# A change to a kernel

A Trainium2 kernel in Tile. Each change is traced through the code before it is run; then its result is given, and at the end why.

## The inputs

From the reference program:

~~~python
kernel_name = 'mk_seq_preln_d1_jaxref_r4_bfeaa9'
_drawn_inputs = setup_inputs
def setup_inputs(seed: int=0):
    np.random.seed(seed)
    _w = jnp.asarray
    def _L0_attn_setup():
        import jax, jax.numpy as jnp
        import numpy as np
        from jax import lax
        DIM = 256
        B, N = (4, 1024)
        def _rmsnorm(x, gamma):
            scale = jnp.asarray(x.shape[-1], x.dtype) ** 0.5
            norm = jnp.sqrt(jnp.sum(x * x, axis=-1, keepdims=True))
            return x / jnp.maximum(norm, 1e-12) * scale * gamma
        key = jax.random.key(seed)
        k1, k2 = jax.random.split(key)
        x = jax.random.normal(k1, (B, N, DIM), dtype=jnp.float32)
        w_qkva = jax.random.normal(k2, (3 * DIM, DIM), dtype=jnp.float32) * DIM ** (-0.5)
        gamma = jnp.ones((DIM,), dtype=jnp.float32)
        return {'x': x, 'w_qkva': w_qkva, 'gamma': gamma}
    _L0_attn_in = _L0_attn_setup()
    def _L0_ffn_setup():
        import jax, jax.numpy as jnp
        import numpy as np
        D_MODEL = 256
        HIDDEN = 1024
        NUM_ROUTED = 7
        TOP_K = 2
        def _swiglu(x_flat, wg, wu, wd):
            g = jnp.einsum('nd,edh->enh', x_flat, wg)
            u = jnp.einsum('nd,edh->enh', x_flat, wu)
            h = jax.nn.silu(g) * u
            return jnp.einsum('enh,ehd->end', h, wd)
        key = jax.random.key(seed)
        ks = jax.random.split(key, 8)
        s = 0.02
        return {'x': jax.random.normal(ks[0], (4, 512, D_MODEL), jnp.float32), 'router_w': jax.random.normal(ks[1], (NUM_ROUTED, D_MODEL), jnp.float32) * s, 'w_gate': jax.random.normal(ks[2], (NUM_ROUTED, D_MODEL, HIDDEN), jnp.float32) * s, 'w_up': jax.random.normal(ks[3], (NUM_ROUTED, D_MODEL, HIDDEN), jnp.float32) * s, 'w_down': jax.random.normal(ks[4], (NUM_ROUTED, HIDDEN, D_MODEL), jnp.float32) * s, 'sw_gate': jax.random.normal(ks[5], (1, D_MODEL, HIDDEN), jnp.float32) * s, 'sw_up': jax.random.normal(ks[6], (1, D_MODEL, HIDDEN), jnp.float32) * s, 'sw_down': jax.random.normal(ks[7], (1, HIDDEN, D_MODEL), jnp.float32) * s}
    _L0_ffn_in = _L0_ffn_setup()
    _d = {'L0_attn_x': _L0_attn_in['x'], 'L0_attn_w_qkva': _L0_attn_in['w_qkva'], 'L0_attn_gamma': _L0_attn_in['gamma'], 'L0_ffn_router_w': _L0_ffn_in['router_w'], 'L0_ffn_w_gate': _L0_ffn_in['w_gate'], 'L0_ffn_w_up': _L0_ffn_in['w_up'], 'L0_ffn_w_down': _L0_ffn_in['w_down'], 'L0_ffn_sw_gate': _L0_ffn_in['sw_gate'], 'L0_ffn_sw_up': _L0_ffn_in['sw_up'], 'L0_ffn_sw_down': _L0_ffn_in['sw_down']}
    _x0 = _d['L0_attn_x']
    _d['L0_attn_x'] = jax.random.normal(jax.random.fold_in(jax.random.key(seed), 1), (4, 1024, 256), dtype=_x0.dtype)
    del _x0
    return _d
def setup_inputs(seed=0):
    import zlib
    import numpy as np
    out = dict(_drawn_inputs(seed))
    spreads = {'L0_attn_gamma': (1.0, 0.2)}
    factors = {'L0_ffn_router_w': 4.691,
     'L0_ffn_w_gate': 3.991,
     'L0_ffn_w_up': 3.944,
     'L0_ffn_w_down': 3.948,
     'L0_ffn_sw_gate': 2.85,
     'L0_ffn_sw_up': 2.817,
     'L0_ffn_sw_down': 2.818}
    for name, (base, spread) in spreads.items():
        noise = np.random.default_rng([zlib.crc32(name.encode()), seed]).standard_normal(out[name].shape)
        drawn = base * np.exp(spread * noise) if base else spread * noise
        out[name] = jnp.asarray(drawn.astype(out[name].dtype))
    for name, factor in factors.items():
        out[name] = (out[name] * factor).astype(out[name].dtype)
    return out
~~~

## The kernel

This version passes the check below.

~~~python
from collections import deque
from contextlib import ExitStack
import concourse.bass as bass
import concourse.tile as tile
from concourse import mybir
from concourse.bass import ts
from concourse.masks import make_identity, make_upper_triangular
from concourse._compat import with_exitstack
FP = mybir.dt.float32
AF = mybir.ActivationFunctionType
ALU = mybir.AluOpType
AX = mybir.AxisListType
P = 128
LN_EPS = 1e-5
NORM2_MIN = 1e-24
@with_exitstack
def kernel_body(
    ctx: ExitStack,
    tc: tile.TileContext,
    x: bass.AP,
    w_qkva: bass.AP,
    gamma: bass.AP,
    router_w: bass.AP,
    w_gate: bass.AP,
    w_up: bass.AP,
    w_down: bass.AP,
    sw_gate: bass.AP,
    sw_up: bass.AP,
    sw_down: bass.AP,
    out: bass.AP,
):
    nc = tc.nc
    B, S, D = x.shape
    E, _, F = w_gate.shape
    ND = D // P
    NF = F // P
    NO = w_qkva.shape[0] // P
    TB = 512
    NT = TB // P
    BPB = S // TB
    NBLK = B * BPB
    NTILE = NBLK * NT
    EARLY = 5
    LAG = 4
    LA, NA = 512, 14
    LB, NB = 256, 5
    LC, NC = 128, 6
    NS = 1
    SLOTS = NA * LA + NB * LB + NC * LC
    NU = 2 * B * S // LC // 2
    places = [(b, j) for j in range(BPB) for b in range(B)]
    x_t = x.rearrange("b (j t p) d -> b j p t d", p=P, t=NT)
    out_t = out.rearrange("b (j t p) d -> b j p t d", p=P, t=NT)
    const = ctx.enter_context(tc.tile_pool(name="const", bufs=1))
    res = ctx.enter_context(tc.tile_pool(name="res", bufs=1))
    work = ctx.enter_context(tc.tile_pool(name="work", bufs=2))
    small = ctx.enter_context(tc.tile_pool(name="small", bufs=2))
    hp = ctx.enter_context(tc.tile_pool(name="hp", bufs=16))
    blk = ctx.enter_context(tc.tile_pool(name="blk", bufs=12))
    wp = ctx.enter_context(tc.tile_pool(name="wp", bufs=2))
    sp = ctx.enter_context(tc.tile_pool(name="sp", bufs=NF // 2))
    ps_mm = ctx.enter_context(tc.tile_pool(name="ps_mm", bufs=6, space=bass.MemoryType.PSUM))
    ps_o = ctx.enter_context(tc.tile_pool(name="ps_o", bufs=2, space=bass.MemoryType.PSUM))
    ordered = {mybir.EngineType.PE, mybir.EngineType.DVE, mybir.EngineType.Activation, mybir.EngineType.SP}
    ctx.enter_context(tc.manual_schedule(engines=ordered))
    xs = tc.dram_tile([SLOTS, D], FP, name="xs")
    ys = tc.dram_tile([SLOTS, D], FP, name="ys")
    FH = F // 2
    NP = NF // 2
    sums_of = tc.dram_tile([(E + 1) * NP, P, 4 * 2 * P], FP, name="sums_of")
    acc = [res.tile([P, NT, D], FP, tag=f"acc{s}", name=f"acc{s}") for s in range(NBLK)]
    xnT = [None] * NBLK
    full = [P, NTILE, E]
    oh = [res.tile(full, FP, tag=f"oh{k}", name=f"oh{k}") for k in range(2)]
    wt = [res.tile([P, NTILE], FP, tag=f"wt{k}", name=f"wt{k}") for k in range(2)]
    lg = res.tile(full, FP, tag="lg", name="lg")
    pre = res.tile(full, FP, tag="pre", name="pre")
    tot = res.tile([P, E, NTILE], FP, tag="tot", name="tot")
    mv2 = res.tile([P, NTILE, 2], FP, tag="mv2", name="mv2")
    roots = res.tile([P, NBLK + 2, 2 * NT], FP, tag="roots", name="roots")
    rstd = {}
    def load_x(s):
        b, j = places[s]
        nc.sync.dma_start(out=acc[s], in_=x_t[b, j])
    for t in range(NT):
        queue = nc.sync if t % 2 == 0 else nc.scalar
        queue.dma_start(out=acc[0][:, t, :], in_=x_t[0, 0][:, t, :])
    gam = const.tile([ND, P], FP, tag="gam", name="gam")
    nc.scalar.dma_start(out=gam, in_=gamma.rearrange("(c p) -> c p", p=P))
    wq = [blk.tile([P, NO // 2, D], FP, tag="blk", name=f"wq{k}") for k in range(2)]
    for k in range(2):
        nc.sync.dma_start(
            out=wq[k], in_=w_qkva.rearrange("(k o p) d -> k p o d", k=2, p=P)[k]
        )
    rw = work.tile([E, D], FP, tag="row", name="rw", bufs=8)
    nc.scalar.dma_start(out=rw, in_=router_w)
    for s in range(1, 4):
        load_x(s)
    def two_matrices(name, gate, up):
        t = wp.tile([P, 2, ND, F], FP, tag="wgu", name=f"wgu{name}")
        for k, w in enumerate((gate, up)):
            nc.sync.dma_start(out=t[:, k], in_=w.rearrange("(c p) f -> p c f", p=P))
        return t
    def third_matrix(name, down):
        t = wp.tile([P, NF, D], FP, tag="wd", name=f"wd{name}")
        nc.sync.dma_start(out=t, in_=down.rearrange("(c p) f -> p c f", p=P))
        return t
    shared = [two_matrices("_s", sw_gate[0], sw_up[0]), third_matrix("_s", sw_down[0])]
    for s in range(4, NBLK):
        load_x(s)
    ident = const.tile([P, P], FP, tag="ident", name="ident")
    make_identity(nc, ident)
    zero = const.tile([P, 1, D], FP, tag="zero", name="zero")
    nc.gpsimd.memset(zero, 0.0)
    zeros = nc.sync.dma_start(
        out=xs.rearrange("(p r) d -> p r d", p=P), in_=zero.to_broadcast([P, SLOTS // P, D])
    )
    nc.sync.dma_start(
        out=ys[SLOTS - (NC - NS) * LC :, :].rearrange("(p r) d -> p r d", p=P),
        in_=zero.to_broadcast([P, NC - NS, D]),
    )
    below = const.tile([P, P], FP, tag="below", name="below")
    make_upper_triangular(nc, below, val=1.0, diag=False)
    ones = const.tile([P, P], FP, tag="ones", name="ones")
    nc.gpsimd.memset(ones, 1.0)
    prio = const.tile([P, E], FP, tag="prio", name="prio")
    for e in range(E):
        nc.gpsimd.memset(prio[:, e : e + 1], float(E - e))
    step_i = const.tile([P, NU], mybir.dt.int32, tag="step_i", name="step_i")
    nc.gpsimd.iota(step_i, pattern=[[1, NU]], base=0, channel_multiplier=0)
    step = const.tile([P, NU], FP, tag="step", name="step")
    nc.gpsimd.tensor_copy(step, step_i)
    going = const.tile([P, E, NTILE], FP, tag="going", name="going")
    nc.gpsimd.memset(going, 1.0)
    nc.gpsimd.memset(going[:, :, 0:1], 0.0)
    def stats(s, mv, which):
        for t in range(NT):
            st = small.tile([P, 6], FP, tag="st", name=f"st{which}_{s}_{t}", bufs=4)
            nc.vector.bn_stats(st, acc[s][:, t, :])
            nc.vector.bn_aggr(mv[:, t, :], st)
    def normalized(s, t, mv, scale, which):
        xn = work.tile([P, D], FP, tag="row", name=f"xn{which}_{s}_{t}", bufs=8)
        nc.vector.tensor_scalar(
            xn, acc[s][:, t, :], mv[:, t, 0:1], scale[:, t : t + 1], ALU.subtract, ALU.mult
        )
        return xn
    def transposed(xn, s, which):
        dst = blk.tile([P, ND, TB], FP, tag="blk", name=f"T{which}_{s}")
        pts = [ps_mm.tile([P, TB], FP, tag="mm", name=f"pt{which}_{s}_{c}") for c in range(ND)]
        for t in range(NT):
            for c in range(ND):
                nc.tensor.transpose(pts[c][:, ts(t, P)], xn[t][:, ts(c, P)], ident)
        for c in range(ND):
            nc.scalar.copy(dst[:, c, :], pts[c])
        return dst
    xn1, hT, xn2, made, last = {}, {}, {}, {}, {}
    mv1 = {}
    def stats1(s):
        mv1[s] = small.tile([P, NT, 2], FP, tag="mv1", name=f"mv1_{s}", bufs=3)
        stats(s, mv1[s], 1)
    def norm(two, one):
        n = max(one - 2, 0) if one is not None else two
        root = roots[:, n if two is not None else NBLK + one]
        if two is not None:
            nc.vector.tensor_scalar_add(root[:, :NT], mv2[:, ts(two, NT), 1], LN_EPS)
        if one is not None:
            v = mv1[one][:, :, 1]
            nc.vector.tensor_scalar(root[:, NT:], v, LN_EPS, NORM2_MIN / D, ALU.add, ALU.mult)
            nc.vector.tensor_tensor(root[:, NT:], root[:, NT:], v, ALU.max)
        at = slice(0 if two is not None else NT, 2 * NT if one is not None else NT)
        nc.vector.reciprocal(root[:, at], root[:, at])
        nc.scalar.activation(root[:, at], root[:, at], AF.Sqrt)
        if two is not None:
            rstd[two] = root[:, :NT]
            mv = mv2[:, ts(two, NT), :]
            xn2[two] = [normalized(two, t, mv, rstd[two], 2) for t in range(NT)]
        if one is not None:
            xn1[one] = [normalized(one, t, mv1[one], root[:, NT:], 1) for t in range(NT)]
    def turn1(s):
        hT[s] = transposed(xn1.pop(s), s, 1)
    def qkva(s, c):
        b, j = places[s]
        ps = {}
        for k, part in ((2, "a"), (1, "kv"), (0, "q")):
            ps[part] = ps_mm.tile([P, TB], FP, tag="mm", name=f"{part}_{s}_{c}")
            for kc in range(ND):
                nc.tensor.matmul(
                    ps[part],
                    lhsT=wqT[:, kc, ts(k * ND + c, P)],
                    rhs=hT[s][:, kc, :],
                    start=(kc == 0),
                    stop=(kc == ND - 1),
                )
        a = hp.tile([P, TB], FP, tag="h", name=f"a_{s}_{c}")
        nc.scalar.activation(a, ps["a"], AF.Sigmoid)
        y = hp.tile([P, TB], FP, tag="h", name=f"y_{s}_{c}")
        nc.vector.tensor_tensor_scan(
            y, a, ps["kv"], 0.0 if j == 0 else last[b, c], ALU.mult, ALU.add
        )
        qy = hp.tile([P, TB], FP, tag="h", name=f"qy_{s}_{c}")
        nc.vector.tensor_mul(qy, ps["q"], y)
        if j + 1 < BPB:
            last[b, c] = const.tile([P, 1], FP, tag=f"last{b}_{c}", name=f"last{b}_{c}")
            nc.vector.tensor_copy(last[b, c], y[:, TB - 1 : TB])
        made[s, c] = qy
    def residual(s, c):
        qy = made.pop((s, c))
        pt = ps_o.tile([P, NT, P], FP, tag="o", name=f"pt_y{s}_{c}")
        for t in range(NT):
            nc.tensor.transpose(pt[:, t, :], qy[:, ts(t, P)], ident)
        nc.vector.tensor_add(acc[s][:, :, ts(c, P)], pt, acc[s][:, :, ts(c, P)])
    def stats2(s):
        stats(s, mv2[:, ts(s, NT), :], 2)
    def turn2(s):
        xnT[s] = transposed(xn2.pop(s), s, 2)
    def logits(s):
        pl = ps_o.tile([P, NT, E], FP, tag="o", name=f"pl_{s}")
        for t in range(NT):
            for c in range(ND):
                nc.tensor.matmul(
                    pl[:, t, :],
                    lhsT=xnT[s][:, c, ts(t, P)],
                    rhs=rwT[:, c, :],
                    start=(c == 0),
                    stop=(c == ND - 1),
                )
        nc.vector.tensor_copy(lg[:, ts(s, NT), :], pl)
    def weight_sums(e):
        w = shared[0] if e == E else two_matrices(f"_sum{e}", w_gate[e], w_up[e])
        kept = []
        for p in range(NP):
            t = sp.tile([P, 4, 2, P], FP, tag="s", name=f"s_sum{e}_{p}")
            lo, hi = ts(p, P), slice(FH + p * P, FH + (p + 1) * P)
            a11, a12 = w[:, :, 0, lo], w[:, :, 1, lo]
            a21, a22 = w[:, :, 0, hi], w[:, :, 1, hi]
            s1, s2, s3, s4 = (t[:, k] for k in range(4))
            nc.gpsimd.tensor_tensor(s1, a21, a22, ALU.add)
            nc.gpsimd.tensor_tensor(s3, a11, a21, ALU.subtract)
            nc.gpsimd.tensor_tensor(s2, s1, a11, ALU.subtract)
            nc.gpsimd.tensor_tensor(s4, a12, s2, ALU.subtract)
            nc.sync.dma_start(
                out=sums_of[e * NP + p], in_=t.rearrange("p k m f -> p (k m f)")
            )
            kept.append(t)
        return kept
    def route(g, first, n):
        at = slice(first, first + n)
        part = [P, n, E]
        prio_b = prio.unsqueeze(1).broadcast_to(part)
        def largest(logits, k):
            m = small.tile([P, n], FP, tag=f"m{k}", name=f"m{k}_{g}")
            nc.vector.tensor_reduce(m, logits, AX.X, ALU.max)
            hot = oh[k][:, at, :]
            nc.vector.tensor_tensor(hot, logits, m.unsqueeze(2).broadcast_to(part), ALU.is_equal)
            nc.vector.tensor_mul(hot, hot, prio_b)
            mp = small.tile([P, n], FP, tag=f"mp{k}", name=f"mp{k}_{g}")
            nc.vector.tensor_reduce(mp, hot, AX.X, ALU.max)
            nc.vector.tensor_tensor(hot, hot, mp.unsqueeze(2).broadcast_to(part), ALU.is_equal)
            return m, hot
        m1, oh1 = largest(lg[:, at, :], 0)
        rest = small.tile(part, FP, tag="rest", name=f"rest_{g}")
        nc.vector.scalar_tensor_tensor(rest, oh1, -3.0e38, lg[:, at, :], ALU.mult, ALU.add)
        yield
        m2, oh2 = largest(rest, 1)
        dm = small.tile([P, n], FP, tag="dm", name=f"dm_{g}")
        nc.vector.tensor_sub(dm, m1, m2)
        nc.scalar.activation(wt[0][:, at], dm, AF.Sigmoid)
        nc.scalar.activation(wt[1][:, at], dm, AF.Sigmoid, scale=-1.0)
        both = small.tile(part, FP, tag="both", name=f"both_{g}")
        nc.vector.tensor_add(both, oh1, oh2)
        yield
        yield
        for what, lhsT in (("pre", below), ("tot", ones)):
            ps = ps_o.tile(part, FP, tag="o", name=f"p{what}_{g}")
            nc.tensor.matmul(ps, lhsT=lhsT, rhs=both, start=True, stop=True)
            if what == "pre":
                nc.vector.tensor_copy(pre[:, at, :], ps)
            else:
                nc.vector.tensor_copy(tot[:, :, at].rearrange("p e t -> p t e"), ps)
    def row(name, shape=None):
        shape = shape or [P, E]
        if shape[0] == P and len(shape) == 3 and shape[1] * shape[2] > D // 4:
            return work.tile(shape, FP, tag="row", name=name, bufs=8)
        return small.tile(shape, FP, tag=name, name=name, bufs=1)
    def scan(name, src, keep, shape):
        flat = (lambda v: v.rearrange("p a b -> p (a b)")) if len(shape) == 3 else (lambda v: v)
        t = row(name, shape)
        nc.vector.tensor_tensor_scan(flat(t), flat(keep), flat(src), 0.0, ALU.mult, ALU.add)
        return t
    def over(name, n, size, first, k):
        bounds = row(f"{name}_b", [P, k])
        nc.vector.tensor_scalar(bounds, step[:, :k], float(size), float(first), ALU.mult, ALU.add)
        cmp = row(f"{name}_c", [P, E, k])
        nc.vector.tensor_tensor(
            cmp,
            n.unsqueeze(2).broadcast_to([P, E, k]),
            bounds.unsqueeze(1).broadcast_to([P, E, k]),
            ALU.is_gt,
        )
        r = row(name)
        nc.vector.tensor_reduce(r, cmp, AX.X, ALU.add)
        return r
    def owner(name, ends, k):
        cmp = row(f"{name}_c", [P, k, E])
        nc.vector.tensor_tensor(
            cmp,
            ends.unsqueeze(1).broadcast_to([P, k, E]),
            step[:, :k].unsqueeze(2).broadcast_to([P, k, E]),
            ALU.is_le,
        )
        r = row(name, [P, k])
        nc.vector.tensor_reduce(r, cmp, AX.X, ALU.add)
        nc.vector.tensor_scalar_min(r, r, float(E - 1))
        whole = small.tile([P, k], mybir.dt.int32, tag=f"{name}_i", name=f"{name}_i", bufs=1)
        nc.vector.tensor_copy(whole, r)
        return whole
    to, own = [], {}
    def places_of_tokens():
        upto = scan("upto", tot, going, [P, E, NTILE])
        count = row("count")
        nc.vector.tensor_copy(count, upto[:, :, NTILE - 1])
        c = over("c", count, LC, 0, NU)
        yield
        half_c = over("half_c", c, 2, 1, NU // 2)
        odd = row("odd")
        nc.vector.scalar_tensor_tensor(odd, half_c, -2.0, c, ALU.mult, ALU.add)
        nodd = row("nodd", [P, 1])
        nc.vector.tensor_reduce(nodd, odd, AX.X, ALU.add)
        nc.vector.tensor_scalar(nodd, nodd, E - 0.5, None, ALU.is_gt)
        nc.vector.tensor_add(c[:, E - 1 : E], c[:, E - 1 : E], nodd)
        yield
        def ends(name, v):
            e = scan(f"{name}_end", v, ones[:, :E], [P, E])
            s = row(f"{name}_start")
            nc.vector.tensor_sub(s, e, v)
            return s, e
        def granted(name, v, n, over=None):
            s, e = ends(f"{name}_want", v)
            if over is not None:
                nc.vector.tensor_scalar(s, s, over, None, ALU.add)
            g = row(name)
            nc.vector.tensor_scalar(g, s, -1.0, float(n), ALU.mult, ALU.add)
            nc.vector.tensor_scalar_max(g, g, 0.0)
            nc.vector.tensor_tensor(g, g, v, ALU.min)
            return g, e[:, E - 1 : E]
        fa = over("fa", c, 4, 3, NU // 4)
        three = row("three")
        nc.vector.scalar_tensor_tensor(three, fa, -4.0, c, ALU.mult, ALU.add)
        nc.vector.tensor_scalar(three, three, 2.5, None, ALU.is_gt)
        na, all_ = granted("na", fa, NA)
        more_, _ = granted("na3", three, NA, all_)
        nc.vector.tensor_add(na, na, more_)
        sa, ea = ends("na", na)
        left = row("left")
        nc.vector.scalar_tensor_tensor(left, na, -4.0, c, ALU.mult, ALU.add)
        nc.vector.tensor_scalar_max(left, left, 0.0)
        nb, _ = granted("nb", over("fb", left, 2, 1, NU // 2), NB)
        sb, eb = ends("nb", nb)
        yield
        last_ = row("last")
        nc.vector.scalar_tensor_tensor(last_, nb, -2.0, left, ALU.mult, ALU.add)
        sc, ec = ends("nc", last_)
        base = row("base")
        nc.vector.tensor_scalar_mul(base, sa, float(LA))
        bound = [row("bound0"), row("bound1")]
        nc.vector.tensor_scalar_mul(bound[0], na, float(LA))
        nc.vector.scalar_tensor_tensor(bound[1], nb, float(LB), bound[0], ALU.mult, ALU.add)
        shift = [row("shift0"), row("shift1")]
        at_b = row("at_b")
        nc.vector.tensor_scalar(at_b, sb, float(LB), float(NA * LA), ALU.mult, ALU.add)
        nc.vector.tensor_sub(at_b, at_b, bound[0])
        nc.vector.tensor_sub(shift[0], at_b, base)
        at_c = row("at_c")
        nc.vector.tensor_scalar(
            at_c, sc, float(LC), float(NA * LA + NB * LB), ALU.mult, ALU.add
        )
        nc.vector.tensor_sub(at_c, at_c, bound[1])
        nc.vector.tensor_sub(shift[1], at_c, at_b)
        yield
        def wide(v):
            return v.unsqueeze(1).broadcast_to(full)
        nc.vector.tensor_sub(upto, upto, tot)
        rank = row("rank", full)
        nc.vector.tensor_add(rank, pre, upto.rearrange("p e t -> p t e"))
        slot = row("slot", full)
        nc.vector.tensor_add(slot, rank, wide(base))
        for k in range(2):
            more = row("more", full)
            nc.vector.tensor_tensor(more, rank, wide(bound[k]), ALU.is_ge)
            nc.vector.tensor_mul(more, more, wide(shift[k]))
            nc.vector.tensor_add(slot, slot, more)
            if k == 0:
                yield
        for k in range(2):
            nc.vector.tensor_mul(oh[k], oh[k], slot)
            r = row(f"slot{k}", [P, NTILE])
            nc.vector.tensor_reduce(r, oh[k], AX.X, ALU.add)
            whole = res.tile([P, NTILE], mybir.dt.int32, tag=f"to{k}", name=f"to{k}")
            nc.vector.tensor_copy(whole, r)
            to.append(whole)
        yield
        own["a"] = owner("own_a", ea, NA)
        own["b"] = owner("own_b", eb, NB)
        own["c"] = owner("own_c", ec, NC)
        taken = small.tile([P, 1], mybir.dt.int32, tag="taken", name="taken", bufs=1)
        nc.vector.tensor_copy(taken, ec[:, E - 1 : E])
        own["taken"] = taken
    sent = []
    def behind(later, earlier):
        wait = mybir.DependencyInfo(mybir.DependencyClass.Sync, mybir.DependencyReason.DATA)
        tc.add_manual_dep(later.ins, earlier.ins.name, wait)
    def scatter(q):
        s, t = divmod(q, NT)
        xn = work.tile([P, D], FP, tag="row", name=f"xo_{q}", bufs=8)
        nc.vector.tensor_scalar(
            xn, acc[s][:, t, :], mv2[:, q, 0:1], rstd[s][:, t : t + 1], ALU.subtract, ALU.mult
        )
        for k in range(2):
            ins = nc.gpsimd.indirect_dma_start(
                out=xs,
                out_offset=bass.IndirectOffsetOnAxis(ap=to[k][:, q : q + 1], axis=0),
                in_=xn,
                in_offset=None,
            )
            tc.declare_no_dep(ins.ins, group="slots", reason="rows of different slots")
            tc.add_to_no_dep_group("slots", ins.ins)
            behind(ins, zeros)
            sent.append(ins)
        if t == NT - 1:
            scattered.add(s)
            sums_back(s)
    scattered, sums = set(), {}
    def sums_back(s):
        if s in scattered and s in sums:
            nc.vector.tensor_copy(acc[s], sums.pop(s))
    class Job:
        n = TB
        n_hidden, n_output = NF, NT
        turn_at = NF - 2
        out_after = range(NF)
        common = None
        def load_weights(self):
            pass
        def load_rows(self):
            pass
        def load_sums(self, p):
            pass
        def load_last(self):
            pass
        def turn(self):
            pass
        def end(self):
            pass
        def tile(self, pool, shape, tag, what):
            if self.common is None:
                return pool.tile(shape, FP, tag=tag, name=f"{what}{self.name}")
            if what not in self.common:
                self.common[what] = pool.tile(shape, FP, tag=tag, name=f"{what}_spare")
            return self.common[what]
        def hidden(self, f):
            n = self.n
            if f == 0:
                self.h = []
            ps = []
            for m, what in enumerate("gu"):
                ps.append(ps_mm.tile([P, TB], FP, tag="mm", name=f"{what}_{self.name}_{f}"))
                for c in range(ND):
                    nc.tensor.matmul(
                        ps[-1][:, :n],
                        lhsT=self.w[0][:, m, c, ts(f, P)],
                        rhs=self.x[:, c, :n],
                        start=(c == 0),
                        stop=(c == ND - 1),
                    )
            self.swiglu(*ps, f, n)
        def swiglu(self, pg, pu, f, n):
            sg = self.tile(hp, [P, TB], "h", f"sg{f}")
            nc.scalar.activation(sg[:, :n], pg[:, :n], AF.Silu)
            h = self.tile(hp, [P, TB], "h", f"h{f}")
            nc.vector.tensor_mul(h[:, :n], pu[:, :n], sg[:, :n])
            self.h.append(h)
        def output(self, t):
            po = ps_o.tile([P, D], FP, tag="o", name=f"o_{self.name}_{t}")
            for f in range(NF):
                nc.tensor.matmul(
                    po,
                    lhsT=self.h[f][:, ts(t, P)],
                    rhs=self.w[1][:, f, :],
                    start=(f == 0),
                    stop=(f == NF - 1),
                )
            self.take(po, t)
    class Shared(Job):
        def __init__(self, s):
            self.s, self.name, self.w = s, f"s{s}", shared
            if s == EARLY - 1:
                self.turn_at = self.n_hidden - 1
        x = property(lambda self: xnT[self.s])
        def swiglu(self, pg, pu, f, n):
            sg = hp.tile([P, TB], FP, tag="h", name=f"sg_{self.name}_{f}")
            nc.scalar.activation(sg, pg, AF.Sigmoid)
            nc.vector.tensor_mul(sg, pg, sg)
            h = hp.tile([P, TB], FP, tag="h", name=f"h_{self.name}_{f}")
            nc.vector.tensor_mul(h, pu, sg)
            self.h.append(h)
        def take(self, po, t):
            s = self.s
            if t == 0:
                self.sum = acc[s] if s in scattered else None
                if self.sum is None:
                    self.sum = blk.tile([P, NT, D], FP, tag="blk", name=f"sum{s}")
            nc.vector.tensor_add(self.sum[:, t, :], po, acc[s][:, t, :])
            if self.sum is not acc[s] and t == NT - 1:
                sums[s] = self.sum
                sums_back(s)
    class Big(Job):
        n_hidden, turn_at, out_after = 2 * NP, NP + 1, range(0, 2 * NP, 2)
        def token_sums(self):
            half = self.n // 2
            t = blk.tile([P, 4, TB // 2], FP, tag="blk", name=f"t_{self.name}")[:, :, :half]
            b11, b12 = self.x[:, 0, :half], self.x[:, 0, half : self.n]
            b21, b22 = self.x[:, 1, :half], self.x[:, 1, half : self.n]
            nc.vector.tensor_sub(t[:, 0], b12, b11)
            nc.vector.tensor_sub(t[:, 1], b22, t[:, 0])
            nc.vector.tensor_sub(t[:, 2], b22, b12)
            nc.vector.tensor_sub(t[:, 3], b21, t[:, 1])
            self.b = {"11": b11, "21": b21, "22": b22}
            self.b.update((f"t{k + 1}", t[:, k]) for k in range(4))
        def product(self, to, p, a, b, more=False):
            lo, hi = ts(p, P), slice(FH + p * P, FH + (p + 1) * P)
            for m in range(2):
                w = self.w[0][:, m]
                if a[0] == "s":
                    lhsT = self.sums_[p][:, int(a[1]) - 1, m]
                else:
                    lhsT = {"11": w[:, 0, lo], "12": w[:, 1, lo], "22": w[:, 1, hi]}[a]
                nc.tensor.matmul(
                    to[:, m, :],
                    lhsT=lhsT,
                    rhs=self.b[b],
                    start=not more and m == 0,
                    stop=True,
                    skip_group_check=True,
                )
        def bank(self, what, p):
            t = ps_mm.tile([P, 2, TB // 2], FP, tag="mm", name=f"{what}_{self.name}_{p}")
            return t[:, :, : self.n // 2]
        def row(self, what, p):
            t = hp.tile([P, 2, TB // 2], FP, tag="h", name=f"{what}_{self.name}_{p}")
            return t[:, :, : self.n // 2]
        def first(self, p):
            c11, s2t2 = self.bank("c11", p), self.bank("st", p)
            self.product(c11, p, "11", "11")
            self.product(s2t2, p, "s2", "t2")
            v = self.row("v", p)
            nc.scalar.copy(v, s2t2)
            nc.vector.tensor_add(v, c11, v)
            self.c11[p], self.v[p] = c11, v
        def hidden(self, k):
            p, second = divmod(k, 2)
            half, n = self.n // 2, self.n
            if k == 0:
                self.h, self.c11, self.v, self.part = [None] * NF, {}, {}, {}
                self.first(0)
            if not second:
                c12, c21 = self.bank("c12", p), self.bank("c21", p)
                self.product(c12, p, "s1", "t1")
                self.product(c21, p, "s3", "t3")
                lo, hi = (
                    blk.tile([P, 2, TB], FP, tag="blk", name=f"gu{r}_{self.name}_{p}")
                    for r in range(2)
                )
                w = self.row("w", p)
                nc.vector.tensor_add(w, c12, self.v[p])
                nc.vector.tensor_add(hi[:, :, half:n], c21, w)
                self.part[p] = c12, c21, lo, hi
                if p + 1 < NP:
                    self.first(p + 1)
                if p:
                    self.finish(p - 1)
            else:
                c12, c21, lo, hi = self.part[p]
                c11 = self.c11[p]
                self.product(c11, p, "12", "21", more=True)
                self.product(c12, p, "s4", "22", more=True)
                self.product(c21, p, "22", "t4", more=True)
                nc.scalar.copy(lo[:, :, :half], c11)
                nc.vector.tensor_add(lo[:, :, half:n], c12, self.v[p])
                nc.vector.tensor_add(hi[:, :, :half], c21, self.v[p])
                if p + 1 == NP:
                    self.finish(p)
        def finish(self, p):
            n = self.n
            for r, gu in enumerate(self.part.pop(p)[2:]):
                f = p + r * NP
                sg = hp.tile([P, TB], FP, tag="h", name=f"sg_{self.name}_{f}")
                self.silu(sg[:, :n], gu[:, 0, :n])
                h = hp.tile([P, TB], FP, tag="h", name=f"h_{self.name}_{f}")
                nc.vector.tensor_mul(h[:, :n], gu[:, 1, :n], sg[:, :n])
                self.h[f] = h
        def silu(self, to, g):
            nc.scalar.activation(to, g, AF.Silu)
        def sums_from(self, p, e):
            if p == 0:
                self.sums_ = []
            t = sp.tile([P, 4, 2, P], FP, tag="s", name=f"s_{self.name}_{p}")
            nc.sync.dma_start(out=t.rearrange("p k m f -> p (k m f)"), in_=e)
            self.sums_.append(t)
    class Late(Big):
        def __init__(self, s, before):
            self.s, self.name, self.before = s, f"s{s}", before
            if s == NBLK - 1:
                self.out_after = (2, 4, 6)
        x = property(lambda self: xnT[self.s])
        def load_weights(self):
            if self.before:
                self.w = self.before.w
            else:
                self.w = [two_matrices("_l", sw_gate[0], sw_up[0])]
        def load_sums(self, p):
            if self.before:
                self.sums_ = self.before.sums_
            else:
                self.sums_from(p, sums_of[E * NP + p])
        def load_last(self):
            if not self.before:
                self.w.append(third_matrix("_l", sw_down[0]))
        def turn(self):
            self.token_sums()
        def take(self, po, t):
            nc.vector.tensor_add(acc[self.s][:, t, :], po, acc[self.s][:, t, :])
            arrived(self.s, t)
    class Routed(Job):
        def __init__(self, name, kind, at, n, first):
            self.name, self.kind, self.at, self.n = f"_{name}", kind, at, n
            self.nt = self.n_output = n // P
            self.rows = slice(first, first + n)
            self.done = False
        def load_weights(self):
            own_ = own[self.kind]
            self.e = nc.sync.value_load(
                own_[0:1, self.at : self.at + 1], min_val=0, max_val=E - 1
            )
            w = self.tile(wp, [P, 2, ND, F], "wgu", "wgu")
            for m, matrix in enumerate((w_gate, w_up)):
                nc.sync.dma_start(
                    out=w[:, m],
                    in_=matrix[bass.ds(self.e, 1)].rearrange("e (c p) f -> p (e c) f", p=P),
                )
            self.w = [w]
        def load_rows(self):
            self.xr = self.tile(blk, [P, NT, D], "blk", "x")
            load = nc.sync.dma_start(
                out=self.xr[:, : self.nt, :],
                in_=xs[self.rows, :].rearrange("(p t) d -> p t d", t=self.nt),
            )
            if self is routed[0]:
                for ins in sent:
                    behind(load, ins)
        def load_last(self):
            wd = self.tile(wp, [P, NF, D], "wd", "wd")
            nc.sync.dma_start(
                out=wd, in_=w_down[bass.ds(self.e, 1)].rearrange("e (c p) f -> p (e c) f", p=P)
            )
            self.w.append(wd)
        def turn(self):
            self.x = self.tile(blk, [P, ND, TB], "blk", "xT")
            for c in range(ND):
                pt = ps_o.tile([P, TB], FP, tag="o", name=f"pt_x{self.name}_{c}")
                for t in range(self.nt):
                    nc.tensor.transpose(pt[:, ts(t, P)], self.xr[:, t, ts(c, P)], ident)
                nc.scalar.copy(self.x[:, c, : self.n], pt[:, : self.n])
        def take(self, po, t):
            if t == 0:
                self.y = self.tile(blk, [P, NT, D], "blk", "y")
            nc.scalar.copy(self.y[:, t, :], po)
        def end(self):
            nc.sync.dma_start(
                out=ys[self.rows, :].rearrange("(p t) d -> p t d", t=self.nt),
                in_=self.y[:, : self.nt, :],
            )
            self.done = True
    class Large(Routed, Big):
        def load_sums(self, p):
            at = sums_of[bass.ds(self.e * NP + p, 1)]
            self.sums_from(p, at.rearrange("e p r -> p (e r)"))
        def turn(self):
            super().turn()
            self.token_sums()
    class Small(Routed):
        n_hidden, turn_at = F // TB, F // TB - 1
        def __init__(self, *args):
            super().__init__(*args)
            self.n_output = 2
        def whole(self):
            self.load_rows()
            self.load_weights()
            self.load_last()
            self.turn()
            for f in range(self.n_hidden):
                self.hidden(f)
            for t in range(self.n_output):
                self.output(t)
            self.end()
        def hidden(self, f):
            if f == 0:
                self.h = []
            ps = []
            for m, what in enumerate("gu"):
                ps.append(ps_mm.tile([P, TB], FP, tag="mm", name=f"{what}_{self.name}_{f}"))
                for c in range(ND):
                    nc.tensor.matmul(
                        ps[-1],
                        lhsT=self.x[:, c, :P],
                        rhs=self.w[0][:, m, c, ts(f, TB)],
                        start=(c == 0),
                        stop=(c == ND - 1),
                    )
            self.swiglu(*ps, f, TB)
        def output(self, t):
            if t == 0:
                rows, self.h = self.h, []
                for k, h in enumerate(rows):
                    pt = ps_o.tile([P, TB], FP, tag="o", name=f"pt_h{self.name}_{k}")
                    for f in range(TB // P):
                        nc.tensor.transpose(pt[:, ts(f, P)], h[:, ts(f, P)], ident)
                    hT_ = self.tile(hp, [P, TB], "h", f"hT{k}")
                    nc.scalar.copy(hT_, pt)
                    self.h += [hT_[:, ts(f, P)] for f in range(TB // P)]
            else:
                super().output(0)
    def spare_blocks(jobs):
        taken = nc.values_load(own["taken"][0:1, 0:1], min_val=0, max_val=NC)
        with tc.If(taken > jobs[0].at, preferred_fallthrough_block=False):
            for job in jobs:
                job.whole()
    def pieces(jobs):
        before = None
        def load(job, after):
            after.load_rows()
            after.load_weights()
            if not isinstance(job, Big):
                for p in range(NP):
                    after.load_sums(p)
        for n, job in enumerate(jobs):
            after = jobs[n + 1] if n + 1 < len(jobs) else Job()
            if after is not routed[0] and job not in spare:
                load(job, after)
            left = before.n_output if before else 0
            for f in range(job.n_hidden):
                job.hidden(f)
                if f == job.turn_at:
                    after.turn()
                if isinstance(job, Big) and f % 2 and after is not routed[0]:
                    after.load_sums(f // 2)
                yield
                last_f = f + 1 == job.n_hidden
                while left and (last_f or f in job.out_after):
                    before.output(before.n_output - left)
                    left -= 1
                    if not left:
                        before.end()
                        if job in spare:
                            spare_blocks(spare[job])
                            load(job, after)
                        if after is not routed[0]:
                            after.load_last()
                    yield
                    if not last_f:
                        break
            if not before and after is not routed[0]:
                after.load_last()
            before = job
        for t in range(before.n_output):
            before.output(t)
            if t + 1 == before.n_output:
                before.end()
            yield
    def gather(q, k):
        yg = work.tile([P, D], FP, tag="row", name=f"yg{q}_{k}", bufs=8)
        nc.gpsimd.indirect_dma_start(
            out=yg,
            out_offset=None,
            in_=ys,
            in_offset=bass.IndirectOffsetOnAxis(ap=to[k][:, q : q + 1], axis=0),
        )
        return yg
    def add_rows(q):
        s, t = divmod(q, NT)
        for k in range(2):
            yg = gather(q, k)
            nc.vector.scalar_tensor_tensor(
                acc[s][:, t, :], yg, wt[k][:, q : q + 1], acc[s][:, t, :], ALU.mult, ALU.add
            )
    stats1(0)
    norm(None, 0)
    gamT = const.tile([P, ND], FP, tag="gamT", name="gamT")
    pt = ps_o.tile([P, TB], FP, tag="o", name="pt_gam")
    nc.tensor.transpose(pt[:, :ND], gam, ident[:ND, :ND])
    nc.scalar.copy(gamT, pt[:, :ND])
    wqT = const.tile([P, ND, NO * P], FP, tag="wqT", name="wqT")
    for o in range(0, NO, 3):
        for c in range(ND):
            pt = ps_mm.tile([P, TB], FP, tag="mm", name=f"pt_w{c}_{o}")
            for k in range(3):
                nc.tensor.transpose(pt[:, ts(k, P)], wq[o // 3][:, k, ts(c, P)], ident)
            nc.scalar.mul(wqT[:, c, o * P : (o + 3) * P], pt[:, : 3 * P], gamT[:, c : c + 1])
    turn1(0)
    rwT = const.tile([P, ND, E], FP, tag="rwT", name="rwT")
    for c in range(ND):
        pt = ps_o.tile([P, TB], FP, tag="o", name=f"pt_rw{c}")
        nc.tensor.transpose(pt[:, :E], rw[:, ts(c, P)], ident[:E, :E])
        nc.vector.tensor_copy(rwT[:, c, :], pt[:, :E])
    stats1(1)
    norm(None, 1)
    early = [Shared(s) for s in range(EARLY)]
    late = []
    for s in range(EARLY, NBLK):
        late.append(Late(s, late[-1] if late else None))
    a = [Large(f"a{k}", "a", k, LA, k * LA) for k in range(NA)]
    b = [Routed(f"b{k}", "b", k, LB, NA * LA + k * LB) for k in range(NB)]
    c = [Small(f"c{k}", "c", k, LC, NA * LA + NB * LB + k * LC) for k in range(NC)]
    tiles = {}
    c, rest = c[:NS], c[NS:]
    for job in rest:
        job.common = tiles
    spare = {b[0]: rest[:2], b[1]: rest[2:]}
    routed = [*c, b[0]]
    routed += [x for pair in zip(b[1:], a) for x in pair] + a[NB - 1 :]
    work_left = pieces(early + routed + late)
    def fill(n):
        for _ in range(n):
            next(work_left)
            next(routing, None)
    def drain():
        for _ in routing:
            next(work_left)
    groups = {4: (0, 4 * NT), 7: (4 * NT, 3 * NT), NBLK: (7 * NT, NT)}
    routing = iter(())
    for s in range(NBLK + 1):
        if s < NBLK:
            qkva(s, 0)
        else:
            fill(2)
        if s > 0:
            turn2(s - 1)
        if s < NBLK:
            qkva(s, 1)
        else:
            fill(1)
        if s > 0:
            logits(s - 1)
        if s in groups:
            drain()
            routing = route(s, *groups[s])
        if s < NBLK:
            residual(s, 0)
        if s + 1 < NBLK:
            turn1(s + 1)
        if s + 2 < NBLK:
            stats1(s + 2)
        if 1 < s < NBLK:
            fill(1)
        if s < NBLK:
            residual(s, 1)
            stats2(s)
            norm(s, s + 2 if s + 2 < NBLK else None)
        if 1 < s < NBLK:
            fill(1)
        if s < NBLK:
            kept = weight_sums(s)
    drain()
    routing = places_of_tokens()
    drain()
    routed[0].load_weights()
    routed[0].load_last()
    for q in range(NTILE):
        scatter(q)
        if q % 8:
            fill(1)
    routed[0].load_rows()
    due = {(s, t): 2 if s >= EARLY else 1 for s in range(NBLK) for t in range(NT)}
    def arrived(s, t):
        due[s, t] -= 1
        b, j = places[s]
        if s == NBLK - 1:
            if not due[s, t]:
                nc.sync.dma_start(out=out_t[b, j][:, t, :], in_=acc[s][:, t, :])
        elif not any(due[s, k] for k in range(NT)):
            nc.sync.dma_start(out=out_t[b, j], in_=acc[s])
    waiting = deque(range(NTILE))
    n = 0
    for _ in work_left:
        if not routed[-1].done:
            continue
        n += 1
        if n > LAG:
            for _ in range(2 if n % 8 == 0 else 1):
                if waiting:
                    q = waiting.popleft()
                    add_rows(q)
                    arrived(*divmod(q, NT))
    while waiting:
        q = waiting.popleft()
        add_rows(q)
        arrived(*divmod(q, NT))
_INS = [
    "L0_attn_x",
    "L0_attn_w_qkva",
    "L0_attn_gamma",
    "L0_ffn_router_w",
    "L0_ffn_w_gate",
    "L0_ffn_w_up",
    "L0_ffn_w_down",
    "L0_ffn_sw_gate",
    "L0_ffn_sw_up",
    "L0_ffn_sw_down",
]
_OUTS = [((4, 1024, 256), "float32")]
def kernel(**inputs):
    import numpy as _np
    import concourse.bacc as _bacc
    import concourse.tile as _tile
    from concourse import mybir as _mybir
    from concourse.bass_utils import run_bass_kernel_spmd as _run
    nc = _bacc.Bacc("TRN2", target_bir_lowering=False, num_devices=1)
    arrays, args = {}, []
    for name in _INS:
        a = _np.ascontiguousarray(inputs[name])
        arrays[f"in_{name}_dram"] = a
        args.append(nc.dram_tensor(f"in_{name}_dram", a.shape, _mybir.dt.from_np(a.dtype), kind="ExternalInput").ap())
    for i, (shape, dtype) in enumerate(_OUTS):
        dt = _mybir.dt.from_np(_np.dtype(dtype))
        args.append(nc.dram_tensor(f"out_{i}_dram", shape, dt, kind="ExternalOutput").ap())
    with _tile.TileContext(nc) as tc:
        kernel_body(tc, *args)
    r = _run(nc, [arrays], core_ids=[0])
    got = tuple(r.results[0][f"out_{i}_dram"] for i in range(len(_OUTS)))
    return got[0]
~~~

## The check

Each version is built for the chip and then run in the instruction-level simulator with its race detector on. The run must end, and the outputs must be finite and agree with the reference within bounds. A version can fail by a data race, a semaphore race, a deadlock, NaN or inf, wrong values, a read of memory that it has not written, or a refusal by the build. The simulator fills memory that was never written with NaN and refuses most reads of bytes that still belong to an earlier tile. Tile gives a tile its slot at its first write; tiles of one tag take their slots in the order in which the code first writes them, while other ready work may be reordered; a deadlock over slots is found when the kernel is built. The race detector takes semaphore waits and drains, with what follows from them, as order. Queue order serves between TensorE's matmuls and transposes, except in the row-tile case below; on another engine it does not order a compute instruction's write after an earlier compute instruction's read, whatever the distance. It also counts as data races, when nothing orders them, two engines on one PSUM bank and 32-partition quadrant, reads included; two matmuls from different row tiles of one tiling mode into one bank and quadrant; and two Pool instructions in which different Q7 cores both read or both write the same 16 partitions, the cores being counted from each operand's start partition. A wait on an engine's compute instruction covers its earlier compute instructions. Most reads of SBUF or PSUM bytes last written under another tensor's name are refused, padding included.

## Change 1, to the kernel above

~~~diff
--- before.py
+++ after.py
@@ -515,6 +515,7 @@
                 sums_back(s)
     class Big(Job):
         n_hidden, turn_at, out_after = 2 * NP, NP + 1, range(0, 2 * NP, 2)
+        gap = None
         def token_sums(self):
             half = self.n // 2
             t = blk.tile([P, 4, TB // 2], FP, tag="blk", name=f"t_{self.name}")[:, :, :half]
@@ -561,7 +562,8 @@
             half, n = self.n // 2, self.n
             if k == 0:
                 self.h, self.c11, self.v, self.part = [None] * NF, {}, {}, {}
-                self.first(0)
+            if k in (0, self.gap):
+                self.first(p)
             if not second:
                 c12, c21 = self.bank("c12", p), self.bank("c21", p)
                 self.product(c12, p, "s1", "t1")
@@ -574,7 +576,7 @@
                 nc.vector.tensor_add(w, c12, self.v[p])
                 nc.vector.tensor_add(hi[:, :, half:n], c21, w)
                 self.part[p] = c12, c21, lo, hi
-                if p + 1 < NP:
+                if p + 1 < NP and k + 2 != self.gap:
                     self.first(p + 1)
                 if p:
                     self.finish(p - 1)
@@ -609,6 +611,8 @@
     class Late(Big):
         def __init__(self, s, before):
             self.s, self.name, self.before = s, f"s{s}", before
+            if not before:
+                self.out_after, self.gap = range(4), 4
             if s == NBLK - 1:
                 self.out_after = (2, 4, 6)
         x = property(lambda self: xnT[self.s])
@@ -724,7 +728,8 @@
                     pt = ps_o.tile([P, TB], FP, tag="o", name=f"pt_h{self.name}_{k}")
                     for f in range(TB // P):
                         nc.tensor.transpose(pt[:, ts(f, P)], h[:, ts(f, P)], ident)
-                    hT_ = self.tile(hp, [P, TB], "h", f"hT{k}")
+                    what = f"hT{k}" if self.common is None else f"sg{k}"
+                    hT_ = self.tile(hp, [P, TB], "h", what)
                     nc.scalar.copy(hT_, pt)
                     self.h += [hT_[:, ts(f, P)] for f in range(TB // P)]
             else:
@@ -744,7 +749,7 @@
                     after.load_sums(p)
         for n, job in enumerate(jobs):
             after = jobs[n + 1] if n + 1 < len(jobs) else Job()
-            if after is not routed[0] and job not in spare:
+            if after is not routed[0]:
                 load(job, after)
             left = before.n_output if before else 0
             for f in range(job.n_hidden):
@@ -760,9 +765,9 @@
                     left -= 1
                     if not left:
                         before.end()
-                        if job in spare:
-                            spare_blocks(spare[job])
-                            load(job, after)
+                        if before is routed[-1]:
+                            for jobs_ in rest[:2], rest[2:]:
+                                spare_blocks(jobs_)
                         if after is not routed[0]:
                             after.load_last()
                     yield
@@ -824,9 +829,7 @@
     c, rest = c[:NS], c[NS:]
     for job in rest:
         job.common = tiles
-    spare = {b[0]: rest[:2], b[1]: rest[2:]}
-    routed = [*c, b[0]]
-    routed += [x for pair in zip(b[1:], a) for x in pair] + a[NB - 1 :]
+    routed = [x for pair in zip(c + b, a) for x in pair] + a[NS + NB :]
     work_left = pieces(early + routed + late)
     def fill(n):
         for _ in range(n):
~~~

### Trace

1. The diff, hunk by hunk.
- `Big.gap = None`: a new class attribute, read in `hidden`.
- `if k in (0, self.gap): self.first(p)`: `first` may also run at k = gap. It touches `c11`, `st` (tag "mm") and `v` (tag "h").
- `k + 2 != self.gap`: skips the look-ahead `first(p + 1)` before the gap.
- `Late.__init__`: late[0] (s = 5) gets `out_after = range(4)`, `gap = 4`.
- `Small.output`: for spare jobs `hT_` becomes the common tile `sg{k}` (tag "h").
- `pieces`: `load(job, after)` always runs at the top of a job.
- `pieces`: both `spare_blocks` calls follow `routed[-1].end()`. They touch the common tiles of tags "wgu", "wd", "blk", "h", "mm" and "o".
- `routed` is reordered and `spare` is removed.

2. Job order. `c + b` = c0, b0..b4 has 6 entries, zipped with a0..a5, then `a[6:]` = a6..a13. That gives c0, a0, b0, a1, ..., b4, a5, a6..a13, which is 20 jobs, each once. `routed[0]` is still c0, so `behind(load, ins)` sits on the same load. `routed[-1]` is a13. No use of `spare[...]` remains.

3. Sums for the new neighbours.
- During c0 (not Big), `load` calls `a0.load_weights()` first, which sets `self.e`, then four `load_sums`.
- During a0, `b0.load_sums` is the empty method.
- During b0, a1 gets its four sums at the top. The `sp` slots are free once a0's products have read them, and those products were all issued before b0 began.
- From a5 on, `after.load_sums(f // 2)` runs at odd f, after `hidden(f)` has issued the last reads of pair f // 2.
- `a0.turn()` runs at c0's `turn_at` = 1, after `a0.load_rows()`.

All of these are in order.

4. The gap for late[0], with NP = 4.
- k=0: `first(0)`, then `first(1)`, since 2 != 4.
- k=2: 4 == gap, so `first(2)` is skipped. `finish(0)` runs.
- k=3: finishes c11[1], c12 and c21 of p = 1.
- k=4: `first(2)` runs before `c12` needs `self.v[2]`. Then `first(3)` and `finish(1)`.
- k=6: `finish(2)`. k=7: `finish(3)`.

Every `v[p]` and `c11[p]` is made before its use. After k = 3 no "mm" bank of late[0] is held, so the spare jobs find their two banks.

5. Where the If blocks land. For job = late[0], before = a13, `left` = 4 and `out_after` = range(4). One output runs after each of f = 0, 1, 2, 3. After f = 3 `left` is 0, `a13.end()` runs, then both `spare_blocks`. So the two `tc.If` blocks stand between `hidden(3)` and `hidden(4)` of late[0].

6. Reuse of `sg{k}`. In `swiglu`, `sg{f}` is written by Silu and read by `tensor_mul(h...)`. In `output(0)` the same tile is rewritten by `nc.scalar.copy(hT_, pt)`, where `pt` comes from transposes of `h{k}`. That product is the last reader of `sg{k}`, so data flow orders the write after the read. The down matmuls then read it under the same tile name. The spare jobs now need 4 "h" tiles instead of 6.

7. Tag "wgu", pool `wp` with `bufs=2`. Which tiles are live at the If?
- a13's `wgu` was loaded at the top of a12. Its last readers are the products of a13's `hidden(7)`, so it is released before late[0] begins.
- `wgu_l` comes from `two_matrices("_l", ...)` in `late[0].load_weights()`, called at the top of a13. It is live through late[0], and through late[1] and late[2] by `self.w = self.before.w`.
- `late[1].load_weights()` at the top of late[0] allocates nothing.
- `wgu_spare` is first written in the first If by c1's `load_weights` and last read in the second If by c5's `hidden`.

That is two live tiles in two slots. `wgu_spare` takes a13's slot, which is freed outside and before the If, so this tag fits.

8. Tag "wd", 2 slots. `wd_l` is loaded by `late[0].load_last()`, which ran during a13 once a12's outputs ended. a13's `wd` is last read by `output(3)`, issued just before `before.end()`. `wd_spare` takes that slot inside the If, and all its readers precede the block. `late[1].load_last()` allocates nothing, so two slots suffice.

9. Tag "h", 16 slots, at the If.
- a13's eight h tiles are released after `output(3)`.
- late[0] holds h[0] and h[4] from `finish(0)`. `v[0]` and `v[1]` are last read at k = 1 and k = 3.
- The spare jobs add 4, for a total of 6.

The peak just before the If is at k = 2: 8 from a13, v1, w, then sg and h twice, about 14. That is within 16. The gap keeps v2 out of this count.

10. Tag "blk", 12 slots, at the If.
- late[0] holds xnT[5], xnT[6], xnT[7], its `t_` tile, and lo and hi of p = 1. That is 6.
- a13's y is freed after the `end()` DMA.
- The spare jobs add x, xT and y, for 9.
- The shared sums that took "blk" tiles (s0 and s1) were copied back during `scatter`. `late[1].turn()` comes at f = 5, after the If.

The total fits with room to spare. For tag "o", a13's `po` tiles are drained by `take` before the block.

11. Gathers against the spare writes to `ys`. `a13.end()` sets `done` within the same generator step that traces both Ifs, before its `yield`. The outer loop sees `done` only afterwards, and `n > LAG` delays the first `add_rows` by four more steps. Every `gather` is traced after the spare `end()` DMAs, on the same DRAM tile `ys`, so Tile records the dependency. Untaken blocks leave those rows at the zeros written at the start.

12. Spare reads of `xs`. Only c0's load carries `behind(load, ins)` on the scatters. The spare loads come from the same sync sequencer, many jobs after that load's semaphore waits, and those waits cover them. The a0 row load is also issued after c0's: c0's top-of-job `load` runs in the final loop, after `routed[0].load_rows()`, provided the fill count stops short of c0. The early jobs and fill calls are unchanged, and `routed[0].load_rows()` kept the same position relative to them.

13. `acc` and `arrived`. `due` counts both the Late `take` and `add_rows`, so the output DMA follows whichever comes last. Both are VectorE updates of one tile, tracked by Tile. late[0]'s outputs run during late[1] with the default `out_after`, which is unchanged.

14. Weighing. No step found a fault. The riskiest new access is the first write of `wgu_spare` and `wd_spare` inside an If while `wgu_l` and `wd_l` stay live. It closes because a13's tiles are last read at `hidden(7)` and at `before.output(...)`, just ahead of `before.end()`. A slot deadlock around the If is the remaining risk, but the counts in steps 7 to 10 do not show one. The forecast is a pass.

Verdict before the run: it passes the check (chance of passing: 77 in 100).

### Result

The version passed the check. It also gave the right result on a Trainium2 chip.

## Why change 1 passed

A near version deadlocked:

~~~text
DeadlockException: Deadlock detected!
Tile g__c1_0_6691 (needed by I-6667, BassTileConditionalBlock from kernel.py::734) is waiting for a slot of tag 'mm' of pool 'ps_mm' (bufs=6); only 3 of that tag's slots are held (by c11_s5_3_6582, c12_s5_3_6623, c21_s5_3_6624), but this control-flow block can't start until as many are free as its body uses.
If the tiles on a line above must be live at the same time, raise bufs= for their tag or give some of them another tag.
  line 933, in kernel: with _tile.TileContext(nc) as tc:
~~~

From that version to this one:

~~~diff
--- before.py
+++ after.py
@@ -516,4 +516,5 @@
     class Big(Job):
         n_hidden, turn_at, out_after = 2 * NP, NP + 1, range(0, 2 * NP, 2)
+        gap = None
         def token_sums(self):
             half = self.n // 2
@@ -562,5 +563,6 @@
             if k == 0:
                 self.h, self.c11, self.v, self.part = [None] * NF, {}, {}, {}
-                self.first(0)
+            if k in (0, self.gap):
+                self.first(p)
             if not second:
                 c12, c21 = self.bank("c12", p), self.bank("c21", p)
@@ -575,5 +577,5 @@
                 nc.vector.tensor_add(hi[:, :, half:n], c21, w)
                 self.part[p] = c12, c21, lo, hi
-                if p + 1 < NP:
+                if p + 1 < NP and k + 2 != self.gap:
                     self.first(p + 1)
                 if p:
@@ -610,4 +612,6 @@
         def __init__(self, s, before):
             self.s, self.name, self.before = s, f"s{s}", before
+            if not before:
+                self.out_after, self.gap = range(4), 4
             if s == NBLK - 1:
                 self.out_after = (2, 4, 6)
@@ -725,5 +729,6 @@
                     for f in range(TB // P):
                         nc.tensor.transpose(pt[:, ts(f, P)], h[:, ts(f, P)], ident)
-                    hT_ = self.tile(hp, [P, TB], "h", f"hT{k}")
+                    what = f"hT{k}" if self.common is None else f"sg{k}"
+                    hT_ = self.tile(hp, [P, TB], "h", what)
                     nc.scalar.copy(hT_, pt)
                     self.h += [hT_[:, ts(f, P)] for f in range(TB // P)]
~~~

The risk was the two `tc.If` blocks, now traced in the middle of late[0]. The rule for the "mm" tag in that version comes from the message: as the message puts it, this control-flow block can't start until as many of that tag's slots are free as its body uses.

In the near version late[0] keeps `out_after = range(0, 2 * NP, 2)`, so a13's outputs follow f = 0, 2, 4, 6 and the If stands after `hidden(6)`. There `c11_s5_3`, `c12_s5_3` and `c21_s5_3` are live, and their last readers are in `hidden(7)`, behind the block. That leaves 3 of 6 "mm" slots. By the code, a spare job makes 4 "mm" tiles (`g` and `u` for 2 values of f), so the first block makes 8 and the second 12. The message does not print how many slots the body needs, only that 3 were too few.

`self.out_after, self.gap = range(4), 4` moves the If to after `hidden(3)`, which closes the p = 1 banks. `k + 2 != self.gap` keeps `first(2)` from opening `c11` for p = 2 across the block, and `k in (0, self.gap)` runs it afterwards. All 6 slots are then free. Whether `range(4)` alone would build with that one bank held: not run.

In the original kernel the If stood in b0 and b1, whose `hidden` consumes its "mm" banks within each call.

The trace in hindsight. The forecast was right. Steps 4 and 5 decided it: the If sits between `hidden(3)` and `hidden(4)`, where no "mm" bank is held. Step 4's "their two banks" is false as the need: the message shows a block unable to start with 3 free. Step 1 errs in two details: `load(job, after)` is still skipped when `after is routed[0]`, and the "mm" and "o" tiles of a spare job come straight from `ps_mm.tile` and `ps_o.tile`, so they are not common tiles. Step 14 ranked "wgu" and "wd" as the riskiest, while the near version failed on "mm". Step 12 left the fill count open as a proviso. Recounted, 15 fills in the block loop, 9 drain steps and 28 scatter fills give 52, against 56 yields of the early jobs, so c0 starts after `routed[0].load_rows()`. The successful build settles the doubt about a slot deadlock.

To carry over. When a `tc.If` is moved into the middle of a pipelined job, list every tile of each tag that is live across it, PSUM banks included. Check the free slots, together with those that the body's own tiles already hold, against what the whole body uses (at most `bufs`), not against one step of it.
